# A change to a kernel

A Trainium2 kernel in Tile for eight cores. Each change is traced through the code before it is run; then its result is given, and at the end why.

## The inputs

From the reference program:

~~~python
kernel_name = 'mk_xattn_ffn_d2_seqx_r8_2c94a7'
~~~

The reference program's inputs, by name, type and shape, before any split over the cores:

~~~text
x: bfloat16 [32, 128, 128]
ctx_1024: bfloat16 [32, 128, 128]
L0_xattn_Wq: bfloat16 [128, 128]
L0_xattn_bq: bfloat16 [128]
L0_xattn_Wk: bfloat16 [128, 128]
L0_xattn_bk: bfloat16 [128]
L0_xattn_Wv: bfloat16 [128, 128]
L0_xattn_bv: bfloat16 [128]
L0_xattn_Wo: bfloat16 [128, 128]
L0_xattn_bo: bfloat16 [128]
L0_ffn_clip_x: bfloat16 [1]
L0_ffn_clip_down: bfloat16 [1]
L0_ffn_w_gate: bfloat16 [352, 128]
L0_ffn_w_up: bfloat16 [352, 128]
L0_ffn_w_down: bfloat16 [128, 352]
L1_xattn_Wq: bfloat16 [128, 128]
L1_xattn_Wk: bfloat16 [128, 128]
L1_xattn_Wv: bfloat16 [128, 128]
L1_xattn_bv: bfloat16 [128]
L1_xattn_Wo: bfloat16 [128, 128]
L1_xattn_bo: bfloat16 [128]
L1_ffn_gate_w: bfloat16 [16, 128]
L1_ffn_expert_bias: bfloat16 [16]
L1_ffn_w1: bfloat16 [16, 128, 128]
L1_ffn_w2: bfloat16 [16, 128, 128]
L1_ffn_w3: bfloat16 [16, 128, 128]
L1_ffn_sw1: bfloat16 [128, 128]
L1_ffn_sw2: bfloat16 [128, 128]
L1_ffn_sw3: bfloat16 [128, 128]
~~~

## The kernel

This version passes the check below. Parts that the changes do not touch are left out, as marked.

~~~python
import numpy as np
import ml_dtypes
import concourse.bass as bass
import concourse.tile as tile
from concourse import mybir
BF = mybir.dt.bfloat16
F32 = mybir.dt.float32
I8 = mybir.dt.int8
I32 = mybir.dt.int32
F16 = mybir.dt.float16
AF = mybir.ActivationFunctionType
ALU = mybir.AluOpType
AX = mybir.AxisListType
GROUPS = [list(range(8))]
MASKED = -1.0e30
def input_shard_spec():
    cores = ("core_a", "core_b", "hbm")
    return {"x": (cores, None, None), "ctx_1024": (cores, None, None)}
def kernel(tc, ins, outs):
    nc = tc.nc
    out = outs[0]
    V, S, G, T, SY = nc.vector, nc.scalar, nc.gpsimd, nc.tensor, nc.sync
# ... lines 23 to 40 left out
    with es:
        cp = es.enter_context(tc.sbuf_pool(name="const", bufs=1))
        wk = es.enter_context(tc.sbuf_pool(name="work", bufs=2))
        dp = es.enter_context(tc.tile_pool(name="dram", bufs=1, space=bass.MemoryType.DRAM))
        pa = es.enter_context(tc.psum_pool(name="pa", bufs=2))
        pc = es.enter_context(tc.psum_pool(name="pc", bufs=1))
        pb = es.enter_context(tc.psum_pool(name="pb", bufs=2))
        tiles = {}
        def sb(shape, dt, name):
            if name not in tiles:
                tiles[name] = cp.tile(shape, dt, name=name)
            return tiles[name]
        def big():
            return pa.tile([128, 2, 512], F32, name="big")
        def alt(shape):
            return pc.tile(shape, F32, name="alt")
        def rt(shape):
            return pc.tile(shape, F32, name="rt")
        def misc(dt=F32, shape=None):
            return pb.tile(shape or [128, 512], dt, name="misc")
        def after(later, earlier):
            tc.add_manual_dep(later.ins, earlier.ins.name, mybir.DependencyInfo(mybir.DependencyClass.NoSync, mybir.DependencyReason.DATA), reason="table order")
        last_pe = [None]
        def heat(n, bank=None):
            if tiles.get("again"):
                return
            if not n:
                return
            ps = {None: lambda: rt([128, 512]), 1: lambda: big()[:, 0, :], 2: lambda: alt([128, 512])}[bank]()
            for _ in range(n):
                a = T.matmul(ps[:] if bank != 1 else ps, ones[:], ones[:].unsqueeze(1).to_broadcast([128, 4, 128]),
                             start=True, stop=True)
                note(a)
        def note(a):
            if last_pe[0] is not None and not tiles.get("again"):
                after(a, last_pe[0])
            last_pe[0] = a
            return a
        chains = {}
        def seq(a, eng=V):
            if eng in chains and not tiles.get("again"):
                after(a, chains[eng])
            chains[eng] = a
            return a
        xb = sb([128, 4, 128], BF, "xb")
        cb = sb([128, 4, 128], BF, "cb")
        wa = sb([128, 4, 128], BF, "wa")
        K = sb([128, cst.shape[1]], BF, "K")
        IDF = sb([128, 128], F32, "IDF")
        waT = sb([128, 8, 128], BF, "waT")
        names = ["L0_xattn_Wq", "L0_xattn_Wk", "L0_xattn_Wv", "L0_xattn_Wo",
                 "L1_xattn_Wq", "L1_xattn_Wk", "L1_xattn_Wv", "L1_xattn_Wo"]
        def ldw(eng, j):
            if j < 4:
                eng.dma_start(out=wa[:, j, :], in_=ins[names[j]][:, :])
            else:
                eng.dma_start_transpose(out=waT[:, j, :], in_=ins[names[j]][:, :])
        SY.dma_start(out=xb[:], in_=ins["x"].rearrange("b s d -> s b d"))
        IC = sb([128, 256], BF, "IC")
        S.dma_start(out=IC[:], in_=ctr_bf[:, :])
        SY.dma_start(out=cb[:], in_=ins["ctx_1024"].rearrange("b s d -> s b d"))
        ldw(S, 1)
        S.preload_act_table_set("natural_log_exp_and_others")
        ldw(SY, 0)
        ldw(SY, 2)
# ... lines 106 to 111 left out
        G.dma_start(out=clip[:, 0:1], in_=ins["L0_ffn_clip_x"][:].unsqueeze(0))
        G.dma_start(out=clip[:, 1:2], in_=ins["L0_ffn_clip_down"][:].unsqueeze(0))
        ebr = sb([1, 16], BF, "ebr")
        G.dma_start(out=ebr[:], in_=ins["L1_ffn_expert_bias"][:].unsqueeze(0))
        CH = [(0, 128), (128, 128), (256, 96)]
# ... lines 117 to 141 left out
        for z_, c_ in ((qz, 1.0), (kz, -4.0 * np.sqrt(8.0))):
            V.memset(z_[:, :, :, 24:32], 0.0)
            V.memset(z_[:, :, :, 24:25], float(c_))
        eps = sb([128, 1], F32, "eps")
        V.memset(eps[:], 1e-5)
        def transpose_group(srcs, dst, eng, tag="misc", noted=False):
            f32 = srcs[0].dtype == F32
            if tag == "big":
                ps = big()[:, 0, :]
            else:
                pool_ = {"misc": pb, "rt": pc}[tag]
                ps = pool_.tile([128, 512 if f32 else 1024], F32 if f32 else BF, name=tag)
            o = 0
            noted = noted or tiles.get("noting")
            for s_ in srcs:
                w = s_.shape[0]
                a = T.transpose(ps[:s_.shape[1], o:o + w], s_, IDF[:w, :w] if f32 else ident[:w, :w])
                if noted:
                    note(a)
                o += w
            if eng is S:
                return S.copy(dst, ps[:dst.shape[0], :o])
            return V.tensor_copy(dst, ps[:dst.shape[0], :o])
        def layernorm(src, dst, b):
            st = wk.tile([128, 6], F32, name="ln_st")
            mv = wk.tile([128, 2], F32, name="ln_mv")
            rs = wk.tile([128, 1], F32, name="ln_rs")
            V.bn_stats(st[:], src[:, b, :])
            V.bn_aggr(mv[:], st[:])
            S.activation(rs[:], mv[:, 1:2], AF.Ln, bias=eps[:], scale=1.0)
            last = S.activation(rs[:], rs[:], AF.Exp, scale=-0.5)
            V.tensor_scalar(dst[:, b, :], src[:, b, :], mv[:, 0:1], rs[:], ALU.subtract, ALU.mult)
            return last
        warm = pb.tile([128, 512], F32, name="misc")
        for _ in range(6):
            T.matmul(warm[:], ones[:], ones[:].unsqueeze(1).to_broadcast([128, 4, 128]), start=True, stop=True)
        mv = sb([128, 4, 2], F32, "mv0")
        rs0 = sb([128, 4], F32, "rs0")
        nrs = sb([128, 4], F32, "nrs")
        for b in range(4):
            st = wk.tile([128, 6], F32, name="ln_st")
            V.bn_stats(st[:], xb[:, b, :])
            V.bn_aggr(mv[:, b, :], st[:])
        xT = sb([128, 512], BF, "xT0b")
        tiles["noting"] = True
        seq(transpose_group([xb[:, b, :] for b in range(4)], xT[:], S), S)
        cT = sb([128, 512], BF, "cT")
        seq(transpose_group([cb[:, b, :] for b in range(4)], cT[:], S, tag="rt"), S)
        seq(S.activation(rs0[:], mv[:, :, 1], AF.Ln, bias=eps[:], scale=1.0), S)
        seq(S.activation(rs0[:], rs0[:], AF.Exp, scale=-0.5), S)
        seq(transpose_group([wa[:, j, :] for j in range(3)], waT[:, 0:3, :].rearrange("p a b -> p (a b)"), V))
        yk = big()
# ... lines 194 to 203 left out
        wqc = sb([128, 2, 128], BF, "wqc")
        seq(S.copy(wqc[:, 0, :], wc[:]), S)
        seq(V.tensor_tensor(wqc[:, 1, :], wc[:], wqc[:, 0, :], ALU.subtract))
        for b in range(4):
            for n_ in range(2):
                note(T.matmul(yk[:, 0, b * 128:(b + 1) * 128], xT[:, b * 128:(b + 1) * 128], wqc[:, n_, :],
                              start=(n_ == 0), stop=(n_ == 1)))
        vp = alt([128, 512])
# ... lines 212 to 218 left out
        def halves(src, dst, b0, b1, second, low):
            sv = src.rearrange("p b (h d) -> p b h d", h=16)
            hi = dst[:, b0:b1, :, 0:8]
            seq(S.copy(hi, sv), S)
            last_dup[0] = G.tensor_copy(dst[:, b0:b1, :, second:second + 8], hi)
            return lambda: seq(V.tensor_tensor(dst[:, b0:b1, :, low:low + 8], sv, hi, ALU.subtract))
        def padded(src, dst, b, tag, eng):
            z = src[:].rearrange("p b (g j) c -> p b g (j c)", g=4)
            return seq(transpose_group([z[:, b, g, :] for g in range(4)], dst[:, b, :, :].rearrange("p g t -> p (g t)"),
                                       eng, tag=tag), eng)
        kp = sb([128, 4, 4, 128], BF, "kp")
        qp = sb([128, 4, 4, 128], BF, "qp")
# ... lines 231 to 235 left out
        def queries(b):
            seq(V.scalar_tensor_tensor(q0f[:, b, :], yk[:, 0, b * 128:(b + 1) * 128], rs0[:, b:b + 1], wb[:, 0, :],
                                       ALU.mult, ALU.add))
        DK = float(1.0 / np.sqrt(8.0))
        outs0, probs0, maxs0, scores0, ats0 = {}, {}, {}, {}, {}
        def score0(n, true_max, s2=None, warm=0):
            b, u = divmod(n, 2)
            if u == 0:
                probs0[b] = wk.tile([128, 4, 4, 128], F16, name="pr0", bufs=3)
                if true_max:
                    maxs0[b] = wk.tile([128, 4, 4], BF, name="nm")
            if true_max:
                nm = maxs0[b]
                s1 = big()
# ... lines 250 to 254 left out
                V.tensor_reduce(nm[:, 2 * u:2 * u + 2, :], s1[:].rearrange("p j (g k) -> p j g k", g=4),
                                AX.X, ALU.max, negate=True)
            s2 = s2 or big()
            scores0[n] = s2
            for _ in range(0 if true_max else warm):
                note(T.matmul(s2[:, 0, :], ones[:], ones[:].unsqueeze(1).to_broadcast([128, 4, 128]),
                              start=True, stop=True))
            if true_max:
                for j2 in range(2):
                    for g in range(4):
# ... lines 265 to 267 left out
            for g in range(4):
                for j2 in range(2):
                    pp = slice(64 * u + 32 * j2, 64 * u + 32 * j2 + 32)
                    note(T.matmul(s2[:, j2, g * 128:(g + 1) * 128], kp[pp, b, g, :], qp[pp, b, g, :],
                                  start=not true_max, stop=True, skip_group_check=true_max))
        def exp0(n):
            b, u = divmod(n, 2)
            seq(S.activation(probs0[b][:, 2 * u:2 * u + 2, :, :].rearrange("p j g q -> p j (g q)"),
                             scores0[n][:], AF.Exp, scale=DK), S)
        def sum0(n):
            b, u = divmod(n, 2)
            pr = probs0[b]
            if u == 0:
                outs0[b] = (rt if b % 2 else alt)([128, 16, 9])
            o = outs0[b]
            for h in range(16):
                if (h % 4) // 2 != u:
                    continue
                ph = pr[:, h % 4, h // 4, :]
                note(T.matmul(o[:, h, :], ph, va0[:, b, h, 0:9], start=True, stop=False, skip_group_check=True))
                note(T.matmul(o[:, h, 0:8], ph, va0[:, b, h, 9:17], start=False, stop=True, skip_group_check=True))
        first = big()
        for _ in range(3):
            note(T.matmul(first[:, 0, :], ones[:], ones[:].unsqueeze(1).to_broadcast([128, 4, 128]),
                          start=True, stop=True))
        lowk0 = halves(kps[:, 0:2, :], kz, 0, 2, 8, 16)
        seq(S.copy(wb[:, 0, :], wbp[:, 0:128]), S)
        lowk0()
        queries(0)
# ... lines 297 to 300 left out
        queries(1)
        seq(S.copy(va0[:, :, :, 0:8], vps), S)
        lowq1 = halves(q0f[:, 1:2, :], qz, 1, 2, 16, 8)
        padded(qz, qp, 0, "rt", S)
# ... lines 305 to 307 left out
        lowq1()
        score0(0, False, first, warm=2)
        padded(kz, kp, 1, "misc", V)
        lowq = halves(q0f[:, 2:4, :], qz, 2, 4, 16, 8)
# ... lines 312 to 320 left out
        exp0(2)
        score0(3, False, warm=1)
        exp0(3)
        score0(4, False, warm=1)
        exp0(4)
        padded(kz, kp, 3, "misc", V)
        padded(qz, qp, 3, "rt", V)
        seq(S.copy(wb[:, 1:3, :].rearrange("p a b -> p (a b)"), wbp[:, 128:384]), S)
        sum0(0)
        wof = sb([128, 128], F32, "wof")
        last_va = seq(transpose_group([wa[:, 3, :]], wof[:], V))
        tiles["noting"] = False
        x1 = sb([128, 4, 128], F32, "x1")
        xs = sb([128, 4, 128], F32, "xs")
        a = G.tensor_tensor(xs[:], xb[:], wb[:, 1:2, :].to_broadcast([128, 4, 128]), ALU.add)
        after(a, last_dup[0])
        rcs = sb([128, 4, 16, 1], F32, "rcs")
# ... lines 338 to 344 left out
        def safe(l, lo, hi, behind=None):
            c = wk.tile([128, 2], F32, name="ck")
            for n_, op in enumerate((ALU.add, ALU.min)):
                a = V.tensor_reduce(c[:, n_:n_ + 1], rcs[:].rearrange("p b h o -> p (b h o)"), AX.X, op)
                if behind is not None:
                    after(a, behind)
            V.tensor_scalar(c[:, 0:1], c[:, 0:1], 1.0 / lo, None, ALU.is_le)
            last_safe[0] = V.scalar_tensor_tensor(okc[:, l, :], c[:, 1:2], 1.0 / hi, c[:, 0:1], ALU.is_ge, ALU.mult)
# ... lines 353 to 368 left out
        def finish(l, b, o, resid, dst):
            D = F32 if l == 0 else BF
            rc = rcs[:, b, :, :]
            V.reciprocal(rc, o[:, :, 8:9])
            at = wk.tile([128, 16, 8], D, name=f"at{l}")
            V.tensor_tensor(at[:], o[:, :, 0:8], rc.to_broadcast([128, 16, 8]), ALU.mult)
            atT = wk.tile([128, 128], D, name=f"atT{l}")
            last_t[0] = transpose_group([at[:].rearrange("p h d -> p (h d)")], atT[:], S)
            y = misc()
            last_y[0] = T.matmul(y[:, 0:128], atT[:], wof[:] if l == 0 else waT[:, 7, :], start=True, stop=True)
            V.tensor_tensor(dst[:, b, :], y[:, 0:128], resid[:, b, :], ALU.add)
        xn1 = sb([128, 4, 128], F32, "xn1")
        red = []
        held = [None]
        last_ln = [None]
        table = [None]
        mxs = sb([128, 4], F32, "mxs")
        def divide0(b):
            o = outs0[b]
            rc = rcs[:, b, :, :]
            seq(V.reciprocal(rc, o[:, :, 8:9]))
            ats0[b] = wk.tile([128, 16, 8], F32, name="at0")
            seq(V.tensor_tensor(ats0[b][:], o[:, :, 0:8], rc.to_broadcast([128, 16, 8]), ALU.mult))
        def turn0(b, tag="misc"):
            at, atT = ats0[b], wk.tile([128, 128], F32, name="atT0")
            seq(transpose_group([at[:].rearrange("p h d -> p (h d)")], atT[:], S, tag=tag, noted=True), S)
            ats0[b] = atT
        def close0(b):
            y = misc()
            note(T.matmul(y[:, 0:128], ats0[b][:], wof[:], start=True, stop=True))
            seq(V.tensor_tensor(x1[:, b, :], y[:, 0:128], xs[:, b, :], ALU.add))
        def stats0(b):
            st = wk.tile([128, 6], F32, name="ln_st")
            seq(V.bn_stats(st[:], x1[:, b, :]))
            return lambda: seq(V.bn_aggr(mv[:, b, :], st[:]))
        xc = sb([128, 4, 128], F32, "xc")
        def centre0(b):
            seq(S.activation(xc[:, b, :], x1[:, b, :], AF.Identity, scale=-1.0, bias=mv[:, b, 0:1]), S)
        def max0(b):
            seq(V.tensor_reduce(mxs[:, b:b + 1], xc[:, b, :], AX.X, ALU.max, apply_absolute_value=True))
        def scale0():
            seq(S.activation(rs0[:], mv[:, :, 1], AF.Ln, bias=eps[:], scale=1.0), S)
            last_ln[0] = seq(S.activation(rs0[:], rs0[:], AF.Exp, scale=-0.5), S)
            mx = sb([128, 4], F32, "mx0")
            seq(V.tensor_tensor(mx[:], mxs[:], rs0[:], ALU.mult))
            seq(V.tensor_reduce(mxs[:, 0:1], mx[:], AX.X, ALU.max))
        def norm0():
            V.tensor_scalar(nrs[:], rs0[:], -1.0, None, ALU.mult)
            V.tensor_tensor(xn1[:], xc[:], nrs[:].unsqueeze(2).to_broadcast([128, 4, 128]), ALU.mult)
        def prep_ffn():
# ... lines 419 to 425 left out
            V.tensor_scalar(q0[:], wmx[:], 1.0 / 127.0, None, ALU.mult)
            V.scalar_tensor_tensor(q1[:], q0[:], -128.0, wmx[:], ALU.mult, ALU.add)
            V.tensor_tensor(q1[:], q1[:], q0[:], ALU.add)
            V.scalar_tensor_tensor(wsc[:], q1[:], 1.0 / 127.0, q0[:], ALU.mult, ALU.add)
            V.scalar_tensor_tensor(q1[:], wsc[:], -128.0, wmx[:], ALU.mult, ALU.add)
            V.tensor_tensor(q1[:], q1[:], wsc[:], ALU.add)
            V.scalar_tensor_tensor(q0[:], wsc[:], 2.0 ** -18, q1[:], ALU.mult, ALU.add)
            V.tensor_scalar(q0[:], q0[:], 0.0, -2.0, ALU.is_lt, ALU.mult)
            V.scalar_tensor_tensor(q0[:], q1[:], 0.0, q0[:], ALU.not_equal, ALU.add)
            V.tensor_scalar(q0[:], q0[:], 2.0 ** -20, 1.0, ALU.mult, ALU.add)
            V.reciprocal(winv[:], wsc[:])
            V.tensor_tensor(winv[:], winv[:], q0[:], ALU.mult)
# ... lines 438 to 449 left out
            cf = sb([1, 2], F32, "cf")
            S.activation(cf[:], clip[:], AF.Exp, scale=-1.0)
            V.tensor_scalar(cf[:], cf[:], 1.0, 127.0, ALU.add, ALU.mult)
            V.reciprocal(cf[:], cf[:])
            cfr = sb([1, 2, 128], F32, "cfr")
# ... lines 455 to 457 left out
        def prep_ffn_t():
            wqb = tiles["wqb"]
            wqT = sb([128, 2, 3, 128], BF, "wqT")
            transpose_group([wqb[:, j, c, :] for j in range(2) for c in range(3)],
                            wqT[:].rearrange("p j c i -> p (j c i)"), V, tag="rt", noted=True)
        def prep_ffn_d():
            wdb = tiles["wdb"]
            wdT = sb([128, 3, 128], BF, "wdT")
            ps = pc.tile([128, 3, 128], BF, name="rt")
            for c, (o_, w) in enumerate(CH):
                note(T.transpose(ps[:w, c, :], wdb[:, o_:o_ + w], ident))
            V.tensor_copy(wdT[:, 0:2, :], ps[:, 0:2, :])
            V.tensor_copy(wdT[:96, 2, :], ps[:96, 2, :])
        def prep_rows():
            ps = rt([128, 512])
            note(T.transpose(ps[0:1, 0:128], tiles["wsc"][:, 6:7], IDF[:, 0:128]))
            note(T.matmul(ps[:, 128:144], gw[:], ident[:16, :16], start=True, stop=True))
            note(T.matmul(ps[:, 256:272], ones[0:1, :], ebr[:], start=True, stop=True))
            sdr = sb([1, 128], F32, "sdr")
            after(S.copy(sdr[:], ps[0:1, 0:128]), last_ln[0])
            gwT = sb([128, 16], F32, "gwT")
            after(S.copy(gwT[:], ps[:, 128:144]), last_ln[0])
            eb = sb([128, 1, 16], F32, "eb")
            after(S.copy(eb[:, 0, :], ps[:, 256:272]), last_ln[0])
        def prep_ffn_s():
            ps = rt([128, 512])
            note(T.matmul(ps[:, 0:128], onesf[:], tiles["sdr"][:], start=True, stop=True))
            sdb = sb([128, 128], F32, "sdb")
            S.copy(sdb[:], ps[:, 0:128])
        va1 = sb([128, 4, 16, 9], BF, "va1")
        G.memset(va1[:], 1.0)
        def prep_attn1():
            kk = big()
            note(T.matmul(kk[:, 0, :], waT[:, 5, :], cT[:], start=True, stop=True))
            ps = alt([128, 512])
            for b in range(4):
                sl = ps[:, b * 128:(b + 1) * 128]
                note(T.matmul(sl, ones[0:1, :], rows[:, 4, :], start=True, stop=False))
                note(T.matmul(sl, cT[:, b * 128:(b + 1) * 128], waT[:, 6, :], start=False, stop=True))
            return kk, ps
        def copy_attn1(kk, ps):
            ktz = sb([128, 4, 512], BF, "ktz")
            for g in range(4):
                after(S.activation(ktz[:, g, :], kk[:, 0, :], AF.Copy, scale=mf[:, 4 + g:5 + g]), table[0])
            after(S.copy(va1[:, :, :, 0:8], ps.rearrange("p (b h d) -> p b h d", b=4, h=16)), table[0])
        def prep_max1():
            kt = sb([128, 512], BF, "kt")
            ps = rt([128, 512])
            T.matmul(ps[:], waT[:, 5, :], cT[:], start=True, stop=True)
            V.tensor_copy(kt[:], ps[:])
            kb = sb([128, 4, 512], BF, "kb")
            for m in range(4):
                V.tensor_scalar(kb[:, m, :], kt[:], mf[:, m:m + 1], None, ALU.mult)
        def global_scale(mx, which, meanwhile):
            m1 = sb([1, 1], F32, f"gm{which}")
            allm = sb([1, 8, 1], F32, f"ga{which}")
            with tc.collective(replica_groups=GROUPS, shared_outs=[allm[:]], sems=1) as cc:
# ... lines 515 to 517 left out
                V.tensor_reduce(m1[:], ps[0:1, 0:128], AX.X, ALU.max)
                if which == 0 and not tiles.get("again"):
                    tc.no_sync_barrier()
                inc = cc.remote_dma_broadcast_einops(allm[:], m1[:], remote_sem=recv, repeat="R p f -> S p R f")
                cc.wait_inc(recv, inc, acquire=[allm[:]])
            meanwhile()
            ps = misc()
            note(T.matmul(ps[:, 0:8], tiles["cfr"][:, which, :], allm[:].rearrange("p r f -> p (r f)"),
                          start=True, stop=True))
            if which == 1:
# ... lines 528 to 533 left out
        gDs = [dp.tile([16, 256], BF, name=f"gD{h}") for h in range(2)]
        def hold_sends():
            allm = sb([1, 8, 1], F32, "ga0")
            for a in (V.tensor_copy(allm[0:1, 0:4, :], waT[0:1, 4:8, 0:1]),
                      V.tensor_copy(allm[0:1, 0:6, 0].rearrange("p (a b) -> p a b", a=3), wmT[0:1, :, 0:17:16, 0])):
                after(a, held[0])
        def body(true_max):
            if true_max:
                for n in range(10):
                    if n < 8:
                        score0(n, true_max)
                        exp0(n)
                    if n >= 2:
                        sum0(n - 2)
                    if n in (3, 5, 7, 9):
# ... lines 549 to 554 left out
                        max0(b)
            else:
                score0(5, False, warm=2)
                exp0(5)
                sum0(1)
                divide0(0)
                sum0(2)
                score0(6, False, warm=1)
                exp0(6)
                turn0(0)
                sum0(3)
                divide0(1)
                score0(7, False, warm=1)
                exp0(7)
                sum0(4)
# ... lines 570 to 600 left out
            scale0()
            if not true_max:
                safe(0, 2.0 ** -11, 2.0 ** 15, behind=chains[V])
                prep_ffn()
                prep_rows()
            table[0] = S.preload_act_table_set("silu_and_others")
            after(table[0], last_ln[0])
            def first_wait():
                norm0()
                if true_max:
                    prep_max1()
                    return
                copy_attn1(*kv1)
                prep_ffn_t()
            sx, ix = global_scale(mxs[:, 0:1], 0, first_wait)
            wqT, wsc = tiles["wqT"], tiles["wsc"]
            sw = wsc[:, 0:6].rearrange("p (j c) -> p j c", j=2)
            xq8 = sb([128, 4, 128], I8, "xq8")
# ... lines 619 to 621 left out
            xqT = sb([128, 512], BF, "xqT")
            transpose_group([xqb[:, b, :] for b in range(4)], xqT[:], V, noted=True)
            if not true_max:
                prep_ffn_d()
            sgu = sb([128, 2, 3], F32, "sgu")
# ... lines 627 to 630 left out
            for c, (o_, w) in enumerate(CH):
                gp = big()
                for j in range(2):
                    note(T.matmul(gp[:w, j, :], wqT[:, j, c, :w], xqT[:], start=True, stop=True))
                if c == 1 and not true_max:
                    prep_ffn_s()
                si = wk.tile([128, 512], F32, name="si")
                last_silu = S.activation(si[:w, :], gp[:w, 0, :], AF.Silu, scale=sgu[:w, 0, c:c + 1])
                V.scalar_tensor_tensor(hf[:w, c, :], gp[:w, 1, :], sgu[:w, 1, c:c + 1], si[:w, :], ALU.mult, ALU.mult)
                V.tensor_reduce(hm[:w, c:c + 1], hf[:w, c, :], AX.X, ALU.max, apply_absolute_value=True)
            pre = S.preload_act_table_set("natural_log_exp_and_others")
            after(pre, last_silu)
            mh = sb([128, 1], F32, "mh")
            V.tensor_reduce(mh[:], hm[:], AX.X, ALU.max)
            sh, ih = global_scale(mh[:], 1, lambda: heat(3))
            wdT, sdb = tiles["wdT"], tiles["sdb"]
            ktz, gwT, eb = (tiles[n] for n in ("ktz", "gwT", "eb"))
            kb = tiles.get("kb")
            hq8 = sb([128, 3, 512], I8, "hq8")
            hqb = sb([128, 3, 512], BF, "hqb")
# ... lines 651 to 658 left out
            y2 = [alt([128, 2, 128])[:], big()[:, 0, 0:256].rearrange("p (b d) -> p b d", b=2)]
            for h in range(2):
                tk = slice(256 * h, 256 * h + 256)
                for c, (o_, w) in enumerate(CH):
                    V.tensor_scalar(hq8[:w, c, tk], hf[:w, c, tk], ih[:w, :], None, ALU.mult)
                    (G.tensor_copy if c == 1 else S.copy)(hqb[:w, c, tk], hq8[:w, c, tk])
                for b in (2 * h, 2 * h + 1):
                    for c, (o_, w) in enumerate(CH):
                        note(T.matmul(y2[h][:, b - 2 * h, :], hqb[:w, c, b * 128:(b + 1) * 128], wdT[:w, c, :],
                                      start=(c == 0), stop=(c == 2)))
            for h in range(2):
                tk = slice(256 * h, 256 * h + 256)
                bb = slice(2 * h, 2 * h + 2)
                V.tensor_tensor(x2[:, bb, :], y2[h], sds[:].unsqueeze(1).to_broadcast([128, 2, 128]), ALU.mult)
                V.tensor_tensor(x2[:, bb, :], x2[:, bb, :], x1[:, bb, :], ALU.add)
                G.tensor_tensor(xr[:, bb, :], x2[:, bb, :], wb[:, 2:3, :].to_broadcast([128, 2, 128]), ALU.add)
                for i in range(2):
                    layernorm(x2, xn2, 2 * h + i)
                heat(0 if h else 5)
                transpose_group([xn2[:, 2 * h + i, :] for i in range(2)], xT2[:, tk], V, noted=True)
                ps = misc(shape=[128, 256])
                note(T.matmul(ps[:], waT[:, 4, :], xT2[:, tk], start=True, stop=True))
                heat(2 if h else 0)
                V.tensor_copy(qt[:, tk], ps[:])
                for m in range(4):
                    if m % 2:
                        S.activation(qb[:, m, tk], qt[:, tk], AF.Copy, scale=mf[:, m:m + 1])
                    else:
                        V.tensor_scalar(qb[:, m, tk], qt[:, tk], mf[:, m:m + 1], None, ALU.mult)
            x3 = sb([128, 4, 128], F32, "x3")
            xn3 = sb([128, 4, 128], F32, "xn3")
            mqk = K[:, 136:264].unsqueeze(1).to_broadcast([128, 4, 128])
            mkq = K[:, 264:392].unsqueeze(1).to_broadcast([128, 4, 128])
            m01 = K[:, 392:520].unsqueeze(1).to_broadcast([128, 8, 128])
            last_rs = [None]
            order = {}
            gates = {}
            x3p = sb([128, 2, 2, 128], F32, "x3p")
            probs1, maxs1, outs1, ats1, halves1 = {}, {}, {}, {}, {}
            mv1 = sb([128, 4, 2], F32, "mv1")
            rs1 = sb([128, 4], F32, "rs1")
            def score1(n, true_max, warm=0):
                b, u = divmod(n, 2)
                tk = slice(b * 128, (b + 1) * 128)
                if u == 0:
                    probs1[b] = wk.tile([128, 4, 4, 128], BF, name="pr1", bufs=3)
                    if true_max:
                        maxs1[b] = wk.tile([128, 4, 4], BF, name="nm")
                if true_max:
                    nm = maxs1[b]
                    s1 = big()
                    for r2 in range(2):
                        T.matmul(s1[:, r2, :], ident, mqk, start=True, stop=False)
                    for r2 in range(2):
                        pp = slice(64 * u + 32 * r2, 64 * u + 32 * r2 + 32)
                        T.matmul(s1[:, r2, :], qt[pp, tk], kb[pp, :, tk], start=False, stop=True)
                    V.tensor_reduce(nm[:, 2 * u:2 * u + 2, :], s1[:].rearrange("p r (m k) -> p r m k", m=4),
                                    AX.X, ALU.max, negate=True)
                s2 = big()
                for _ in range(0 if true_max else warm):
                    note(T.matmul(s2[:, 0, :], ones[:], ones[:].unsqueeze(1).to_broadcast([128, 4, 128]),
                                  start=True, stop=True))
                on_pe = true_max or n in (0, 1, 6, 7)
                for r2 in range(2 if on_pe else 0):
                    a = T.matmul(s2[:, r2, :], ident, mkq, start=True, stop=False, skip_group_check=True)
                    if n > 1:
                        note(a)
                    for m in range(4 if true_max else 0):
                        T.matmul(s2[:, r2, m * 128:(m + 1) * 128],
                                 nm[:, 2 * u + r2, m:m + 1].to_broadcast([128, 128]), ident,
                                 start=False, stop=False, skip_group_check=True)
                for r2 in range(2):
                    note(T.matmul(s2[:, r2, :], ktz[:, 2 * u + r2, tk], qb[:, :, tk], start=not on_pe, stop=True,
                                  skip_group_check=True))
                half = probs1[b][:, 2 * u:2 * u + 2, :, :].rearrange("p r m q -> p (r m) q")
                seq(S.activation(half.rearrange("p a q -> p (a q)"),
                                 s2[:].rearrange("p r x -> p (r x)"), AF.Exp, scale=DK), S)
                if not on_pe:
                    a = (G if n == 5 else V).tensor_tensor(half, half, m01, ALU.mult)
                    if n != 5:
                        seq(a)
            def sum1(n):
                b, u = divmod(n, 2)
                if u == 0:
                    outs1[b] = (rt if b == 1 else alt)([128, 16, 9])
                for h in range(8 * u, 8 * u + 8):
                    note(T.matmul(outs1[b][:, h, :], probs1[b][:, h // 4, h % 4, :], va1[:, b, h, :],
                                  start=True, stop=True))
            def divide1(b):
                o, rc = outs1[b], rcs[:, b, :, :]
                seq(V.reciprocal(rc, o[:, :, 8:9]))
                ats1[b] = wk.tile([128, 16, 8], BF, name="at1")
                seq(V.tensor_tensor(ats1[b][:], o[:, :, 0:8], rc.to_broadcast([128, 16, 8]), ALU.mult))
            def turn1(b):
                at, atT = ats1[b], wk.tile([128, 128], BF, name="atT1")
                seq(transpose_group([at[:].rearrange("p h d -> p (h d)")], atT[:], S, noted=True), S)
                ats1[b] = atT
            def close1(b):
                y = misc()
                last_y[0] = note(T.matmul(y[:, 0:128], ats1[b][:], waT[:, 7, :], start=True, stop=True))
                seq(V.tensor_tensor(x3[:, b, :], y[:, 0:128], xr[:, b, :], ALU.add))
                for i in range(2):
                    SY.dma_start(out=x3p[64 * (b % 2):64 * (b % 2) + 64, b // 2, i, :], in_=x3[i:128:2, b, :])
                st = wk.tile([128, 6], F32, name="ln_st")
                seq(V.bn_stats(st[:], x3[:, b, :]))
                seq(V.bn_aggr(mv1[:, b, :], st[:]))
            def scale1(b):
                rs = rs1[:, b:b + 1]
                seq(S.activation(rs, mv1[:, b, 1:2], AF.Ln, bias=eps[:], scale=1.0), S)
                seq(S.activation(rs, rs, AF.Exp, scale=-0.5), S)
            def root1(b):
                rs, va, t = rs1[:, b:b + 1], sb([128, 4], F32, "va4")[:, b:b + 1], sb([128, 4], F32, "nt4")[:, b:b + 1]
                V.tensor_scalar(va, mv1[:, b, 1:2], 1e-5, None, ALU.add)
                V.tensor_scalar(rs.bitcast(I32), va.bitcast(I32), -0.5, float(0x5f3759df), ALU.mult, ALU.add)
                for _ in range(3):
                    V.scalar_tensor_tensor(t, rs, va, rs, ALU.mult, ALU.mult)
                    V.tensor_scalar(t, t, -0.5, 1.5, ALU.mult, ALU.add)
                    V.tensor_tensor(rs, rs, t, ALU.mult)
            def norm1(b):
                return V.tensor_scalar(xn3[:, b, :], x3[:, b, :], mv1[:, b, 0:1], rs1[:, b:b + 1],
                                       ALU.subtract, ALU.mult)
            def route(h):
                xTf = sb([128, 256], F32, f"xTf{h}")
                transpose_group([xn3[:, 2 * h + i, :] for i in range(2)], xTf[:], V, tag="rt")
                xT = sb([128, 256], BF, f"xT{h}")
                S.copy(xT[:], xTf[:])
                lg = rt([128, 2, 16])
                for i in range(2):
                    T.matmul(lg[:, i, :], xTf[:, i * 128:(i + 1) * 128], gwT[:], start=True, stop=True)
                bp = sb([128, 2, 20], F32, f"bp{h}")
                V.memset(bp[:], 3.0e38)
                V.tensor_tensor(bp[:, :, 0:16], lg[:], eb[:].to_broadcast([128, 2, 16]), ALU.add)
                t8 = sb([128, 2, 8], F32, f"t8{h}")
                rep = sb([128, 2, 20], F32, f"rep{h}")
                for i in range(2):
                    V.max(t8[:, i, :], bp[:, i, :])
                for i in range(2):
                    V.match_replace(rep[:, i, :], t8[:, i, :], bp[:, i, :], -3.0e38)
                ms = sb([128, 2, 16], F32, f"ms{h}")
                V.tensor_scalar(ms[:], rep[:, :, 0:16], -2.0e38, -1.0e30, ALU.is_gt, ALU.mult)
                V.scalar_tensor_tensor(ms[:], lg[:], 0.5, ms[:], ALU.mult, ALU.add)
                mr = sb([128, 2, 1], F32, f"mr{h}")
                V.tensor_reduce(mr[:], ms[:], AX.X, ALU.max, negate=True)
                th = sb([128, 2, 16], F32, f"th{h}")
                for i in range(2):
                    order[f"tanh{h}"] = S.activation(th[:, i, :], ms[:, i, :], AF.Tanh, bias=mr[:, i, :])
                    after(order[f"tanh{h}"], table[0])
                V.tensor_scalar(ms[:], th[:], -1.0, 1.0, ALU.mult, ALU.add)
                V.reciprocal(ms[:], ms[:])
                V.scalar_tensor_tensor(ms[:], th[:], 1.0, ms[:], ALU.add, ALU.mult)
                V.tensor_reduce(mr[:], ms[:], AX.X, ALU.add)
                V.reciprocal(mr[:], mr[:])
                g = sb([128, 2, 16], BF, f"g{h}")
                order[h] = V.tensor_tensor(g[:], ms[:], mr[:].to_broadcast([128, 2, 16]), ALU.mult)
                gates[h] = g
                gate_rows(h)
            def gate_rows(h, noted=False):
                g = gates[h]
                gT = sb([16, 256], BF, f"gT{h}")
                transpose_group([g[:, i, :] for i in range(2)], gT[:], V, tag="rt", noted=noted)
                gD = gDs[h]
                SY.dma_start(out=gD[:], in_=gT[:])
                gB = sb([128, 16, 256], BF, f"gB{h}")
                for i in range(0, 16, 4):
                    SY.dma_start(out=gB[:, i:i + 4, :], in_=gD[i:i + 4, :].unsqueeze(0).to_broadcast([128, 4, 256]))
            groups = [(16,)] + [(e, e + 1) for e in range(0, 16, 2)]
            entered = {}
            sums = {}
            def expert_in(k):
                if k not in entered:
                    h, n_ = divmod(k, 9)
                    xT, es_ = tiles[f"xT{h}"], groups[n_]
                    if k % 3 == 0:
                        gp = [misc(shape=[128, 2, 256]) for _ in range(2)]
                    else:
                        pair = pa.tile([128, 2, 2, 256], F32, name="big")
                        gp = [pair[:, j, :, :] for j in range(2)]
                    for j in range(2):
                        for a_, e in enumerate(es_):
                            a = T.matmul(gp[j][:, a_, :], wmT[:, j, e, :], xT[:], start=True, stop=True)
                    entered[k] = gp, a
                return entered[k]
            for n in range(8):
                score1(n, true_max, warm=1 if n in (2, 3, 4) else 0)
                if n in (5, 7):
                    turn1((n - 5) // 2)
                if n >= 2:
                    sum1(n - 2)
                if n in (3, 5, 7):
                    divide1((n - 3) // 2)
                if n == 6:
                    close1(0)
            scale1(0)
            seq(norm1(0))
            close1(1)
            scale1(1)
            table[0] = seq(S.preload_act_table_set("silu_and_others"), S)
            seq(norm1(1))
            sum1(6)
            sum1(7)
            turn1(2)
            divide1(3)
            route(0)
            close1(2)
            turn1(3)
            for k in range(2):
                expert_in(k)
            close1(3)
            expert_in(2)
            for b in (2, 3):
                root1(b)
                norm1(b)
            route(1)
            kept = {}
            def enter(k):
                h, n_ = divmod(k, 9)
                es_ = groups[n_]
                n = len(es_)
                gp = expert_in(k)[0]
                si = wk.tile([128, 2, 256], BF, name="si2", bufs=4)
                a = S.activation(si[:, :n, :], gp[0][:, :n, :], AF.Silu)
                after(a, order["tanh0"] if k else table[0])
                hh = wk.tile([128, 2, 256], BF, name="hh", bufs=12)
                up = gp[1][:, :n, :]
                if n_ in (2, 5, 7):
                    up_ = wk.tile([128, 2, 256], BF, name="up")
                    S.copy(up_[:], up)
                    up = up_[:]
                V.tensor_tensor(hh[:, :n, :], up, si[:, :n, :], ALU.mult)
                kept[k] = hh
                if k < 15:
                    expert_in(k + 3)
            def leave(k, latest):
                h, n_ = divmod(k, 9)
                es_ = groups[n_]
                hh = kept[k]
                if len(es_) == 2:
                    hg = wk.tile([128, 2, 256], BF, name="hg", bufs=8)
                    on_pool = n_ % 2 and k != 16
                    (G if on_pool else V).tensor_tensor(hg[:], hh[:], tiles[f"gB{h}"][:, es_[0]:es_[0] + 2, :], ALU.mult)
                    hh = hg
                if n_ == 0:
                    sums[h] = alt([128, 2, 256])
                acc = sums[h][:, 0, :]
                for a_, e in enumerate(es_):
                    for i in range(2):
                        a = T.matmul(acc[:, i * 128:(i + 1) * 128], hh[:, a_, i:256:2], wmT[:, 2, e, :],
                                     start=(n_ == 0 and i == 0), stop=(n_ == 8 and a_ == 1), skip_group_check=True)
                        after(a, entered[latest][1])
                if n_ == 8:
                    yo = sb([128, 2, 128], BF, f"yo{h}")
                    V.tensor_tensor(yo[:], acc.rearrange("p (b d) -> p b d", b=2), x3p[:, h, :, :], ALU.add)
            def gather(h):
                yo = tiles[f"yo{h}"]
                every = sb([128, 8, 256], BF, f"every{h}")
                with tc.collective(replica_groups=GROUPS, shared_outs=[every[:]], sems=1) as cc:
                    (recv,) = cc.sems
                    inc = cc.remote_dma_broadcast_einops(every[:], yo[:].rearrange("p b d -> p (b d)"),
                                                         remote_sem=recv, repeat="R p f -> S p R f")
                    cc.wait_inc(recv, inc, acquire=[every[:]])
                for i in range(2):
                    (SY, S)[i].dma_start(
                        out=out.rearrange("a s d -> (a s d)").rearrange("(r h p f) -> h p r f", r=8, h=2, p=128)
                        [h, :, 4 * i:4 * i + 4, :], in_=every[:, 4 * i:4 * i + 4, :])
            leaving = {2: (0,), 8: (1,), 9: (2, 3), 10: (4, 5), 11: (6, 7), 12: (8, 9), 13: (10, 11), 14: (12, 13),
                       15: (14,), 16: (15, 16), 17: (17,)}
            for k in range(18):
                enter(k)
                for j in leaving.get(k, ()):
                    leave(j, min(k + 3, 17))
                if k == 12:
                    if not true_max:
                        safe(1, 2.0 ** -80, 2.0 ** 80, behind=order[1])
                        flag = any_unsafe()
                    gather(0)
            if not true_max:
                bad[0] = nc.values_load(flag[0:1, 0:1], min_val=0, max_val=128) < 128
            gather(1)
        body(False)
        tiles["again"] = True
        with tc.If(bad[0], preferred_fallthrough_block=True):
            body(True)
~~~

## The check

Each version is built for the chip and then run in the instruction-level simulator with its race detector on. The run must end, and the outputs must be finite and agree with the reference within bounds. A version can fail by a data race, a semaphore race, a deadlock, NaN or inf, wrong values, a read of memory that it has not written, or a refusal by the build. The simulator fills memory that was never written with NaN and refuses most reads of bytes that still belong to an earlier tile. Tile gives a tile its slot at its first write; tiles of one tag take their slots in the order in which the code first writes them, while other ready work may be reordered; a deadlock over slots is found when the kernel is built.

## Change 1, to the kernel above

~~~diff
--- before.py
+++ after.py
@@ -701,7 +701,7 @@
                 b, u = divmod(n, 2)
                 tk = slice(b * 128, (b + 1) * 128)
                 if u == 0:
-                    probs1[b] = wk.tile([128, 4, 4, 128], BF, name="pr1", bufs=3)
+                    probs1[b] = wk.tile([128, 4, 4, 128], BF, name="pr1", bufs=4)
                     if true_max:
                         maxs1[b] = wk.tile([128, 4, 4], BF, name="nm")
                 if true_max:
@@ -718,7 +718,7 @@
                 for _ in range(0 if true_max else warm):
                     note(T.matmul(s2[:, 0, :], ones[:], ones[:].unsqueeze(1).to_broadcast([128, 4, 128]),
                                   start=True, stop=True))
-                on_pe = true_max or n in (0, 1, 6, 7)
+                on_pe = true_max or n in (0, 1)
                 for r2 in range(2 if on_pe else 0):
                     a = T.matmul(s2[:, r2, :], ident, mkq, start=True, stop=False, skip_group_check=True)
                     if n > 1:
@@ -734,9 +734,11 @@
                 seq(S.activation(half.rearrange("p a q -> p (a q)"),
                                  s2[:].rearrange("p r x -> p (r x)"), AF.Exp, scale=DK), S)
                 if not on_pe:
-                    a = (G if n == 5 else V).tensor_tensor(half, half, m01, ALU.mult)
-                    if n != 5:
-                        seq(a)
+                    if n in (3, 5, 6):
+                        G.affine_select(out=half, in_=half, pattern=[[0, 8], [256, 128]], compare_op=ALU.is_gt,
+                                        fill=0.0, base=1, channel_multiplier=-258)
+                    else:
+                        seq(V.tensor_tensor(half, half, m01, ALU.mult))
             def sum1(n):
                 b, u = divmod(n, 2)
                 if u == 0:
@@ -751,7 +753,8 @@
                 seq(V.tensor_tensor(ats1[b][:], o[:, :, 0:8], rc.to_broadcast([128, 16, 8]), ALU.mult))
             def turn1(b):
                 at, atT = ats1[b], wk.tile([128, 128], BF, name="atT1")
-                seq(transpose_group([at[:].rearrange("p h d -> p (h d)")], atT[:], S, noted=True), S)
+                eng = S if b == 3 else V
+                seq(transpose_group([at[:].rearrange("p h d -> p (h d)")], atT[:], eng, noted=True), eng)
                 ats1[b] = atT
             def close1(b):
                 y = misc()
@@ -763,17 +766,9 @@
                 seq(V.bn_stats(st[:], x3[:, b, :]))
                 seq(V.bn_aggr(mv1[:, b, :], st[:]))
             def scale1(b):
-                rs = rs1[:, b:b + 1]
-                seq(S.activation(rs, mv1[:, b, 1:2], AF.Ln, bias=eps[:], scale=1.0), S)
+                rs = rs1[:, b:b + 2]
+                seq(S.activation(rs, mv1[:, b:b + 2, 1], AF.Ln, bias=eps[:], scale=1.0), S)
                 seq(S.activation(rs, rs, AF.Exp, scale=-0.5), S)
-            def root1(b):
-                rs, va, t = rs1[:, b:b + 1], sb([128, 4], F32, "va4")[:, b:b + 1], sb([128, 4], F32, "nt4")[:, b:b + 1]
-                V.tensor_scalar(va, mv1[:, b, 1:2], 1e-5, None, ALU.add)
-                V.tensor_scalar(rs.bitcast(I32), va.bitcast(I32), -0.5, float(0x5f3759df), ALU.mult, ALU.add)
-                for _ in range(3):
-                    V.scalar_tensor_tensor(t, rs, va, rs, ALU.mult, ALU.mult)
-                    V.tensor_scalar(t, t, -0.5, 1.5, ALU.mult, ALU.add)
-                    V.tensor_tensor(rs, rs, t, ALU.mult)
             def norm1(b):
                 return V.tensor_scalar(xn3[:, b, :], x3[:, b, :], mv1[:, b, 0:1], rs1[:, b:b + 1],
                                        ALU.subtract, ALU.mult)
@@ -781,7 +776,9 @@
                 xTf = sb([128, 256], F32, f"xTf{h}")
                 transpose_group([xn3[:, 2 * h + i, :] for i in range(2)], xTf[:], V, tag="rt")
                 xT = sb([128, 256], BF, f"xT{h}")
-                S.copy(xT[:], xTf[:])
+                a = S.copy(xT[:], xTf[:])
+                if h == 0:
+                    seq(a, S)
                 lg = rt([128, 2, 16])
                 for i in range(2):
                     T.matmul(lg[:, i, :], xTf[:, i * 128:(i + 1) * 128], gwT[:], start=True, stop=True)
@@ -799,6 +796,8 @@
                 V.scalar_tensor_tensor(ms[:], lg[:], 0.5, ms[:], ALU.mult, ALU.add)
                 mr = sb([128, 2, 1], F32, f"mr{h}")
                 V.tensor_reduce(mr[:], ms[:], AX.X, ALU.max, negate=True)
+            def gate(h):
+                ms, mr = tiles[f"ms{h}"], tiles[f"mr{h}"]
                 th = sb([128, 2, 16], F32, f"th{h}")
                 for i in range(2):
                     order[f"tanh{h}"] = S.activation(th[:, i, :], ms[:, i, :], AF.Tanh, bias=mr[:, i, :])
@@ -839,36 +838,40 @@
                     entered[k] = gp, a
                 return entered[k]
             for n in range(8):
-                score1(n, true_max, warm=1 if n in (2, 3, 4) else 0)
-                if n in (5, 7):
-                    turn1((n - 5) // 2)
-                if n >= 2:
-                    sum1(n - 2)
-                if n in (3, 5, 7):
-                    divide1((n - 3) // 2)
+                score1(n, true_max, warm=1 if n in (2, 3, 4, 5, 6) else 0)
+                if n == 7:
+                    turn1(1)
+                for j in {2: (0,), 3: (1,), 5: (2,), 6: (3,), 7: (4,)}.get(n, ()):
+                    sum1(j)
+                if n in (3, 6):
+                    divide1(n // 3 - 1)
+                if n == 5:
+                    turn1(0)
                 if n == 6:
                     close1(0)
+            close1(1)
+            sum1(5)
+            divide1(2)
             scale1(0)
             seq(norm1(0))
-            close1(1)
-            scale1(1)
-            table[0] = seq(S.preload_act_table_set("silu_and_others"), S)
             seq(norm1(1))
             sum1(6)
+            turn1(2)
             sum1(7)
-            turn1(2)
             divide1(3)
+            close1(2)
             route(0)
-            close1(2)
             turn1(3)
-            for k in range(2):
+            close1(3)
+            for k in range(3):
                 expert_in(k)
-            close1(3)
-            expert_in(2)
+            scale1(2)
+            table[0] = seq(S.preload_act_table_set("silu_and_others"), S)
             for b in (2, 3):
-                root1(b)
-                norm1(b)
+                seq(norm1(b))
+            gate(0)
             route(1)
+            gate(1)
             kept = {}
             def enter(k):
                 h, n_ = divmod(k, 9)
~~~

### Trace

1. The diff, hunk by hunk.
 - `pr1`: `bufs=3` becomes 4 (SBUF pool `work`).
 - `on_pe` shrinks to n in (0, 1) outside the fallback, so n = 6, 7 lose the bias matmuls in `s2`.
 - Masking after the exponential: n = 3, 5, 6 use `G.affine_select` in place on `half`; n = 2, 4, 7 use `m01` on Vector.
 - `turn1`: the PSUM copy moves to Vector except for b = 3.
 - `scale1` covers two columns of `rs1`/`mv1`; `root1` goes.
 - `route(0)`'s copy to `xT0` joins the Scalar chain.
 - `route` is split; `gate(h)` takes `ms{h}` and `mr{h}` from `tiles`.
 - The layer-1 schedule is reordered (tags `alt`, `rt`, `misc`, `big`, `at1`, `atT1`), and the table load moves behind `scale1(2)`.

2. Space for `pr1`. A tile is 4·4·128·2 = 4096 bytes per partition, so growth is 4 KiB, less the small `va4` and `nt4`. The total cannot be formed with lines left out. Four b values now get four slots, so none waits for another inside a body. The fallback body asks for the same tag with the same `bufs`.

3. Is the select legal? `half` is `probs1[b][:, 2u:2u+2]` rearranged to [128, 8, 128], bf16 in SBUF. The pattern `[[0, 8], [256, 128]]` has counts 8 and 128, matching the free dims. The Trainium skill's ban on GpSimd touching PSUM is not met, since `s2` is read by `S.activation` and the select sees only SBUF. The in-place form reads and writes the same element.

4. What does the select keep? The value is 1 − 258p + 256q, kept where it exceeds 0.
 - p = 0: q = 0 gives 1, kept; every q is kept.
 - p = 1: q = 1 gives −1, filled; q = 2 gives 255, kept.
 - p = 64: q = 64 gives −127, filled; q = 65 gives 129, kept.
 - p = 127: q = 127 gives −253; no q survives.
 The kept set is q > p, plus key 0 for every query. Partition is the key, because `ktz` is stationary and `qb` moves. Is that `m01`? The columns 392:520 of `K` are filled in lines left out, so equality cannot be read. The constants are informative: 256 exceeds 2·127, so the q = p + 1 entry stays positive through p = 126, the last that has one, while base 1 keeps only (0, 0) on the diagonal. That is the exact form of a strict mask whose first query keeps one key. A plain causal mask would need none of this. No contradiction is found; this remains the unproved point.

5. Scores n = 6, 7 without the bias. `on_pe` false gives `start=not on_pe`, True, for the matmul from `ktz`, so stale `s2` or the warm matmul in `s2[:, 0, :]` is overwritten. The skill's PSUM page says a first matmul with its flag clears the bits and overwrites. The masked entries are zeroed before `sum1(6)` and `sum1(7)`, which read `probs1[3]` after both halves are masked; Tile tracks these writes, the unchained GpSimd ones included. In the fallback `on_pe` stays True and `ktz`, `kb` and `nm` work as before.

6. Loop order, by hand.
 - n = 2: `sum1(0)` writes `outs1[0]` in `alt`.
 - n = 3: `sum1(1)`, then `divide1(0)` since 3//3 − 1 = 0.
 - n = 5: `sum1(2)` into `rt`, then `turn1(0)` on `ats1[0]`.
 - n = 6: `sum1(3)`, `divide1(1)`, `close1(0)`.
 - n = 7: `turn1(1)`, then `sum1(4)` starts `outs1[2]` in `alt`; `divide1(0)` has already read the old tile.
 - Tail: `close1(1)`, `sum1(5)`, `divide1(2)`, then `sum1(6)` starts `outs1[3]` in `alt` after its last reader. `sum1(7)` precedes `divide1(3)`.
 Each index occurs once and each read follows its write.

7. Could the single `rt` or `alt` slot jam? `outs1[1]` is released by `divide1(1)` at n = 6. `route(0)` then takes `rt` for the transposes and for `lg`, whose last reader is the `ms` operation inside `route`. `gate(0)` takes `rt` for `gT0`, then `route(1)` takes two and `gate(1)` one. `lg` is not held across the split, because `gate` does not read it. `sums[0]` in `alt` waits for `divide1(3)`, already traced. No jam.

8. Could `misc` jam with two slots? The order is turn 0, close 0, turn 1, close 1, turn 2, close 2, turn 3, close 3, then `expert_in(0)` with both. Between that and `enter(0)` nothing takes `misc`: both routes and gates use `rt`. `expert_in(1)` and `expert_in(2)` take the two `big` slots, freed by `enter(1)` and `enter(2)` before `expert_in(4)` and `expert_in(5)` need them. `close1(3)` now precedes the hold, so this order is looser than the old one.

9. `turn1` on Vector. `transpose_group` with V ends in `V.tensor_copy(dst, ps[...])`, bf16 PSUM to bf16 SBUF, a legal read. `at1` has two slots: `divide1(2)` needs tile 0 free, read by `turn1(0)`; `divide1(3)` needs tile 1, read by `turn1(1)`. `atT1` for turn 2 waits on `close1(0)`, for turn 3 on `close1(1)`. All precede.

10. Chains. Does a cycle arise from the new `seq` on the `xT0` copy? `turn1(3)`'s Scalar copy now follows it. The copy needs `xTf0`, the transposes and `norm1(0)`, `norm1(1)`, all traced earlier; none needs `turn1(3)`. Every manual edge points from later to earlier code, and so does each slot wait. No cycle.

11. `scale1`. `scale1(0)` reads `mv1[:, 0:2, 1]`, written by `close1(0)` and `close1(1)`, both before it. `scale1(2)` reads columns 2:4 after `close1(2)` and `close1(3)`. Output [128, 2] matches input [128, 2], bias is [128, 1]. Each `norm1` reads a column already written; nothing printed still calls `root1`.

12. Table sets. `scale1(2)` holds the last Ln and Exp, chained ahead of `preload_act_table_set("silu_and_others")`. `table[0]` is reassigned before `gate(0)`, so both Tanh calls get `after(..., table[0])` on the new load. Silu in `enter(0)` follows `table[0]`, later ones `order["tanh0"]`. The skill's ScalarE page warns that a missing function silently gives wrong numbers, and adds that a compiler pass normally prevents this by a load before every activation that needs one; this ordering avoids extra table loads.

13. Names. `gate` uses `ms`, `mr`, `th`, `g`, `h`; `ms{h}` and `mr{h}` are created by `sb` in `route(h)` before `gate(h)`. `order[1]` exists before `safe(1, ..., behind=order[1])` at k = 12, and `gB{h}` is filled before any `leave` reads it.

14. Weighing. Slots, chains, tables and first writes all close. The riskiest new access is the in-place `affine_select` on `half`: its shape and order close by `pattern=[[0, 8], [256, 128]]` and the tracked read in `sum1`, while its mask rests on constants tailored to a strict mask with key 0 kept. A wrong mask could give finite wrong values; the forecast is a pass.

Verdict before the run: it passes the check (chance of passing: 82 in 100).

### Result

The version passed the check.

## Why change 1 passed

A near version deadlocked:

~~~text
concourse.bass_interp.DeadlockException: Deadlock detected!
Tile misc_1127 (needed by I-1128, InstMatmult from kernel.py::761) is waiting for a slot of tag 'misc' (without tag= or offset=, a tile's tag is its name) of pool 'pb' (bufs=2); all of that tag's slots are held by misc_1118, misc_1119.
Tile big_1225 (needed by I-1226, InstMatmult from kernel.py::837) is waiting for a slot of tag 'big' (without tag= or offset=, a tile's tag is its name) of pool 'pa' (bufs=2); all of that tag's slots are held by big_1122, big_1135.
If the tiles on a line above must be live at the same time, raise bufs= for their tag or give some of them another tag.
[cut]
~~~

From that version to this one:

~~~diff
--- before.py
+++ after.py
@@ -863,8 +863,7 @@
             route(0)
             turn1(3)
-            for k in range(2):
+            close1(3)
+            for k in range(3):
                 expert_in(k)
-            close1(3)
-            expert_in(2)
             scale1(2)
             table[0] = seq(S.preload_act_table_set("silu_and_others"), S)
~~~

The place where the near version broke was `misc`, which has two slots. `expert_in(0)` takes both, because `k % 3 == 0` makes two `misc` tiles, and `enter(0)` frees them. Its Silu is held by `after(a, order["tanh0"] if k else table[0])`. `table[0]` is now the load chained on Scalar behind `scale1(2)`, which reads the `mv1` columns that `close1(2)` and `close1(3)` write. So `close1(3)` must get its `misc` tile before `expert_in(0)` takes both. The line `close1(3)` above `for k in range(3)` ensures that.

The near version had `close1(3)` after `expert_in(0)` and `expert_in(1)`. By the hunk headers, line 761 is the matmul of `close1`, and `close1(3)` is the only close written after a pair of `misc` tiles. So `misc_1127` is the `y` of `close1(3)`, and `misc_1118`, `misc_1119` are the pair of `expert_in(0)`: the close waits for `enter(0)`, that for the table load, that for `scale1(2)`, that for the close. `big_1225`, likely `expert_in(4)`, waits behind the same stop.

The starting kernel also placed `close1(3)` after those two experts. There the load followed only `scale1(1)`, and `root1` served b = 2 and 3 on Vector, so the Silu needed nothing from `close1(3)`. The rule, that a slot wait must not depend on the waiter, comes from the message and the code.

On a chip. No chip run of this version is shown, and a pass in the simulator leaves that open.

The trace in hindsight. The forecast was right. Step 8 decided it: `expert_in(0)` holds both `misc` slots, and `close1(3)` is placed before that hold. Step 10 is right that every slot wait in this version points to earlier code, but it does not follow the path from Silu through `table[0]` and `scale1(2)` to `close1(3)`, which makes the placement necessary. Step 14 ranked the `affine_select` as riskiest instead. Step 4 rested on left-out lines, since the fill of `m01` is not printed; the pass settles that the select agrees with the reference within the bounds on these inputs. Step 2 could not form the space total; the build accepted it.

To carry over. When a table load is moved behind more work, check whether a pool slot that this work needs is held by a tile whose reader waits for that load.
